# A change to a kernel

A Trainium2 kernel in raw Bass. Each change is traced through the code before it is run; then its result is given, and at the end why.

## The inputs

From the reference program:

~~~python
kernel_name = 'mk_sandwich_d2_jaxref_r8_d1d54d'
~~~

The reference program's inputs, by name, type and shape:

~~~text
L0_attn_x: float32 [2, 512, 512]
L0_attn_w_qkv: float32 [1536, 512]
L0_attn_w_o: float32 [512, 1024]
L0_attn_qc1_w: float32 [1024, 64, 3]
L0_attn_qc1_b: float32 [1024]
L0_attn_qc2_w: float32 [1024, 1024, 3]
L0_attn_qc2_b: float32 [1024]
L0_attn_kc1_w: float32 [256, 64, 3]
L0_attn_kc1_b: float32 [256]
L0_attn_kc2_w: float32 [256, 256, 3]
L0_attn_kc2_b: float32 [256]
L0_attn_key_temp: float32 [1]
L0_ffn_gate_w: int32 [1376, 512]
L0_ffn_gate_s: float32 [1376, 1]
L0_ffn_up_w: int32 [1376, 512]
L0_ffn_up_s: float32 [1376, 1]
L0_ffn_down_w: int32 [512, 1376]
L0_ffn_down_s: float32 [512, 1]
L1_attn_in_proj_w: float32 [18560, 512]
L1_attn_conv_w: float32 [10240, 1, 4]
L1_attn_conv_b: float32 [10240]
L1_attn_dt_bias: float32 [128]
L1_attn_A_log: float32 [128]
L1_attn_D: float32 [128]
L1_attn_norm_w: float32 [8192]
L1_attn_out_proj_w: float32 [512, 8192]
L1_ffn_up: float32 [16, 32, 128]
L1_ffn_down: float32 [16, 128, 32]
L1_ffn_perm: int32 [512]
~~~

## The kernel

This version passes the check below. Parts that the changes do not touch are left out, as marked.

~~~python
from contextlib import ExitStack
import concourse.bass as bass
from concourse import mybir
ALU = mybir.AluOpType
ACT = mybir.ActivationFunctionType
AX = mybir.AxisListType
F32 = mybir.dt.float32
F32R = mybir.dt.float32r
BF16 = mybir.dt.bfloat16
I32 = mybir.dt.int32
P = 128
B, S, D = 2, 512, 512
NT = B * S // P
ZB = S // P
KD = D // P
BANK = 512
LN_EPS = 1e-5
H0, KV0, HD = 16, 4, 64
LAT, KVD = H0 * HD, KV0 * HD
QT, KVT = LAT // P, KVD // P
TAPS = 3
PADT = TAPS - 1
HF = BANK // HD
# ... lines 24 to 41 left out
        self.ps = ctx.enter_context(nc.psum_tensor("ps", [P, 8, BANK], F32))
        self.x = keep("x", [P, NT, D])
        self.ident = keep("ident", [P, P])
        self.half = keep("half", [P, P])
# ... lines 46 to 50 left out
    def sem(self, name):
        self.sems.append(self.nc.alloc_semaphore(name))
        return self.sems[-1]
# ... lines 54 to 66 left out
def product(pe, out, terms):
    for n, (a_hi, a_lo, b_hi, b_lo) in enumerate(terms):
        pe.matmul(out, a_hi, b_hi, start=(n == 0), stop=False)
        pe.matmul(out, a_hi, b_lo, start=False, stop=False)
        last = pe.matmul(out, a_lo, b_hi, start=False, stop=(n == len(terms) - 1))
    return last
def norm_vector(dve, core, s, normed, x_loaded=None, low=None):
# ... lines 74 to 81 left out
    dve.tensor_scalar(core.vare[:, :], core.mv[:, :, 1], LN_EPS, None, ALU.add).then_inc(s.vare, 1)
    dve.wait_ge(s.rstd, 1)
    for t in range(NT):
        if t >= 2:
            dve.wait_ge(s.turned, t - 1)
        dve.tensor_scalar(normed[:, t % 2, :], core.x[:, t, :], core.mv[:, t, 0:1], core.rstd[:, t:t + 1],
                          ALU.subtract, ALU.mult).then_inc(s.normed, 1)
# ... lines 89 to 92 left out
def low_part(dve, core, s, t, low):
    high_of, low_of, low_done = low
    dve.wait_ge(s.xt, t + 1)
    dve.tensor_tensor(low_of(t), core.ps[:, t % 2, :].rearrange("p (k n) -> p k n", k=KD), high_of(t),
                      ALU.subtract).then_inc(low_done, 1)
def norm_pool(pool, core, s):
    pool.wait_ge(s.vare, 1)
    pool.tensor_tensor(core.rstd[:, :], core.vare[:, :], core.half[:, 0:NT], ALU.pow).then_inc(s.rstd, 1)
def norm_tensor(pe, core, s, normed, low_done=None):
# ... lines 102 to 109 left out
def norm_scalar(act, core, s, xt_of):
    for t in range(NT):
        act.wait_ge(s.turned, t + 1)
        act.activation(xt_of(t), core.ps[:, t % 2, :].rearrange("p (k n) -> p k n", k=KD), ACT.Copy).then_inc(s.xt, 1)
# ... lines 114 to 121 left out
def add_vector(dve, core, s, t, src, scaled):
    dve.bn_stats(core.stats[:, t, :], src).then_inc(s.stats, 1)
# ... lines 124 to 126 left out
    dve.tensor_scalar(core.vare[:, t:t + 1], core.mv[:, t, 1:2], LN_EPS, None, ALU.add).then_inc(s.vare, 1)
# ... lines 128 to 130 left out
    dve.tensor_scalar(scaled[:, t % 2, :], src, core.mv[:, t, 0:1], core.rstd[:, t:t + 1],
                      ALU.subtract, ALU.mult).then_inc(s.scaled, 1)
def add_pool(pool, core, s, t, scaled, at=None):
    at = t if at is None else at
    pool.wait_ge(s.vare, t + 1)
    pool.tensor_tensor(core.rstd[:, t:t + 1], core.vare[:, t:t + 1], core.half[:, 0:1], ALU.pow).then_inc(s.rstd, 1)
    pool.wait_ge(s.scaled, t + 1)
    pool.tensor_tensor(core.x[:, at, :], core.x[:, at, :], scaled[:, t % 2, :], ALU.add).then_inc(s.added, 1)
def attention(core, x_in, w_qkv, w_o, w_c1q, w_c1k, b_c1, w_c2q, w_c2k, b_c2q, b_c2k, key_temp,
# ... lines 140 to 146 stand in the diff
            return outer.enter_context(nc.sbuf_tensor(name, shape, dt))
        q_tok = keep("q_tok", [P, NT, H0, HD])
        k_tok = keep("k_tok", [P, NT, KV0, HD])
        v_tok = keep("v_tok", [P, NT, KVD])
        neg = keep("neg", [P, P])
        with ExitStack() as inner:
            def sb(name, shape, dt=F32):
                return inner.enter_context(nc.sbuf_tensor(name, shape, dt))
            q1 = sb("q1", [P, QT, B, 2, 1 + S // 2])
            k1 = sb("k1", [P, KVT, B, PADT + S])
            head_sum = sb("head_sum", [P, 2, B, S])
            w2 = sb("w2", [P, RAWS, TAPS, BANK])
            w2k = sb("w2k", [P, KVT, TAPS, KVD])
            sel = sb("sel", [P, BANK + KVD])
# ... lines 161 to 163 left out
            w1 = q_flat[:, XTN:XTN + NA * TAPS * P].rearrange("p (m t o) -> p m t o", m=NA, t=TAPS)
# ... lines 165 to 174 left out
            w2_loaded = [core.sem(f"a_w2_loaded{i}") for i in range(RAWS)]
# ... lines 176 to 189 left out
            with nc.Block() as blk:
                @blk.sync
                def _(sp):
                    sp.dma_start(core.ident[:, :], c_ident).then_inc(ident_loaded, 16)
                    for i in range(NT // 2):
                        sp.dma_start(x[:, 2 * i:2 * i + 2, :],
                                     x_in[2 * i * P:(2 * i + 2) * P, :].rearrange("(t p) d -> p t d", p=P)).then_inc(x_loaded[i], 16)
                    sp.dma_start(wqkv[:, :, :], w_qkv.rearrange("(k p) o -> p k o", p=P)).then_inc(wqkv_loaded, 16)
                    sp.dma_start(b1[:, :], b_c1).then_inc(b1_loaded, 16)
                    sp.dma_start(w1[:, 0:QT, :, :], w_c1q.rearrange("m p t o -> p m t o")).then_inc(w1_loaded, 16)
                    sp.dma_start(w1[:, QT:NA, :, :], w_c1k.rearrange("m p t o -> p m t o")).then_inc(w1_loaded, 16)
                    sp.dma_start(sel[:, :], c_sel).then_inc(small_loaded, 16)
                    for c in range(RAWS):
                        sp.dma_start(w2[:, c, :, :], w_c2q[0, :, c * TAPS:(c + 1) * TAPS, :]).then_inc(w2_loaded[c], 16)
# ... lines 204 to 206 left out
                def _(pool):
                    pool.memset(core.half[:, :], -0.5).then_inc(half_set, 1)
# ... lines 209 to 215 left out
                def _(dve):
                    norm_vector(dve, core, ln, normed, x_loaded)
                    for m in range(NA):
# ... lines 219 to 221 left out
                        src = pre[:, m % 2, :, PADT:]
                        if first:
                            dve.tensor_copy(acc, src).then_inc(summed, 1)
                        else:
                            dve.wait_ge(summed, m)
                            dve.tensor_tensor(acc, acc, src, ALU.add).then_inc(summed, 1)
# ... lines 228 to 231 left out
                def _(act):
                    norm_scalar(act, core, ln, lambda t: xt[:, :, t // ZB, 1 + (t % ZB) * P:1 + (t % ZB + 1) * P])
                    act.wait_ge(b1_loaded, 16)
                    def store_conv1(m):
                        for b in range(B):
                            act.wait_ge(c1_ready, 2 * m + b + 1)
                            if m < QT:
                                act.activation(q1[:, m, b, :, 1:], ps[:, 4 + b, :].rearrange("p (j e) -> p e j", e=2),
                                               ACT.Identity, bias=b1[:, m:m + 1]).then_inc(c1_done, 1)
                            else:
                                act.activation(k1[:, m - QT, b, PADT:], ps[:, 4 + b, :], ACT.Identity,
                                               bias=b1[:, m:m + 1]).then_inc(c1_done, 1)
                    for m in range(NA):
                        for b in range(B):
# ... lines 246 to 249 left out
                            act.activation(pre[:, m % 2, b, PADT:], ps[:, (2 * m + b) % 4, :], ACT.Copy).then_inc(pre_done, 1)
# ... lines 251 to 254 left out
                def _(pe):
# ... lines 256 to 260 left out
                    def conv1(m):
                        for b in range(B):
# ... lines 263 to 265 left out
                            for tap in range(TAPS):
                                last = pe.matmul(ps[:, 4 + b, :], w1[:, m, tap, :], pre[:, m % 2, b, tap:tap + S],
                                                 start=(tap == 0), stop=(tap == TAPS - 1))
# ... lines 269 to 293 left out
            early.close()
            cos = sb("cos", [P, 2, ZB, HD // 2])
            sin = sb("sin", [P, 2, ZB, HD // 2])
# ... lines 297 to 306 stand in the diff
            rot = sb("rot", [P, 4, HF, HD // 2])
            ss = sb("ss", [P, HF])
# ... lines 309 to 323 stand in the diff
            ss_done = core.sem("a_ss_done")
            ssc_done = core.sem("a_ssc_done")
            rn_done = core.sem("a_rn_done")
            rnt_done = core.sem("a_rnt_done")
            unit_done = core.sem("a_unit_done")
            rot_done = core.sem("a_rot_done")
# ... lines 330 to 364 stand in the diff
                        rope_q(2 * JT + 2 * j + e)
                rope_q(4 * JT)
            with nc.Block() as blk:
                @blk.sync
                def _(sp):
                    with nc.allow_non_contiguous_dma(reason="rope tables, once"):
                        for table, src in ((cos, c_cos), (sin, c_sin)):
                            sp.dma_start(table[:, 0, :, :], src.rearrange("(z p) j -> p z j", p=P)).then_inc(rope_loaded, 16)
                            sp.dma_start(table[:, 1, :, :].rearrange("p (z e) j -> p z (e j)", e=2),
                                         src.rearrange("(z p e) j -> p z (e j)", p=P, e=2)).then_inc(rope_loaded, 16)
                    sp.dma_start(bk[:, :], b_c2k.partition_broadcast(P)).then_inc(rope_loaded, 16)
                    sp.dma_start(bq[:, :], b_c2q.partition_broadcast(P)).then_inc(rope_loaded, 16)
                    sp.dma_start(temp[:, :], key_temp.partition_broadcast(P)).then_inc(rope_loaded, 16)
# ... lines 378 to 386 stand in the diff
                        else:
                            sp.dma_start(w2[:, r % RAWS, 0:TAPS:2, :], taps[:, 0:TAPS:2, :]).then_inc(w2_loaded[r % RAWS], 16)
                @blk.tensor
                def _(pe):
                    pe.wait_ge(small_loaded, 48)
                    for u in range(NK):
# ... lines 393 to 395 left out
                        dst = ps[:, u % 4, 0:KVD]
                        for c in range(KVT):
                            for tap in range(TAPS):
                                pe.matmul(dst, k1[:, c, b, z * P + tap:(z + 1) * P + tap], w2k[:, c, tap, :],
                                          start=(c == 0 and tap == 0), stop=False)
                        pe.matmul(dst, head_sum[:, 0, b, z * P:(z + 1) * P], sel[:, BANK:],
                                  start=False, stop=True).then_inc(c2_ready, 1)
# ... lines 403 to 426 stand in the diff
                                last.then_inc(pass_ready, 1)
                            if c == QT - 1 and closing:
                                for e in range(2):
                                    tokens = head_sum[:, 1, b, half * 2 * P + e:(half + 1) * 2 * P:2]
                                    last = pe.matmul(ps[:, 2 * j + e, :], tokens, sel[:, 0:BANK], start=False, stop=True)
                                last.then_inc(pass_ready, 1)
                    for r in range(NI - TAIL):
                        item(r, range(JT))
                    for j in range(JT):
                        for r in range(NI - TAIL, NI):
                            item(r, [j])
                @blk.vector
                def _(dve):
# ... lines 440 to 469 stand in the diff
                            for e in range(2):
                                dve.scalar_tensor_tensor(out=part(n, j, e), in0=part(n, j, e), scalar=0.5, in1=ps[:, 2 * j + e, :],
                                                         op0=ALU.mult, op1=ALU.add).then_inc(final_done, 1)
                    def first(u):
# ... lines 474 to 476 left out
                        dve.tensor_tensor(raw[:, u % 2, :, :].rearrange("p h d -> p (h d)"), ps[:, u % 4, 0:KVD], bk[:, :],
                                          ALU.add).then_inc(raw_done, 1)
                    def measure(u):
                        kind, n, t, e = units[u]
                        heads = KV0 if kind == "k" else HF
# ... lines 482 to 484 left out
                        dve.tensor_reduce(ss[:, 0:heads], sq[:, 0:heads, :], AX.X, ALU.add).then_inc(ss_done, 1)
# ... lines 486 to 488 left out
                        dve.tensor_scalar(ssc[:, 0:heads], ss[:, 0:heads], 1e-24, 1.0 if kind == "k" else float(HD),
                                          ALU.max, ALU.mult).then_inc(ssc_done, 1)
                    def scale(u):
                        kind, n, t, e = units[u]
                        heads = KV0 if kind == "k" else HF
                        dve.wait_ge(rn_done, u + 1)
                        if kind == "k":
                            dve.tensor_scalar(rnt[:, 0:heads], rn[:, 0:heads], temp[:, 0:1], None, ALU.mult).then_inc(rnt_done, 1)
                            dve.wait_ge(rnt_done, u + 1)
                            src, by = raw[:, u % 2, :, :], rnt
                        else:
                            src, by = q_tok[:, tile_of(t, e), n * HF:(n + 1) * HF, :], rn
                        if u >= 2:
                            dve.wait_ge(rot_done, 4 * (u - 1))
                        dve.tensor_tensor(unit[:, u % 2, 0:heads, :], src, by[:, 0:heads].unsqueeze(2).to_broadcast([P, heads, HD]),
                                          ALU.mult).then_inc(unit_done, 1)
                    def turn(u):
                        kind, n, t, e = units[u]
                        heads = KV0 if kind == "k" else HF
                        dst = k_tok[:, t, :, :] if kind == "k" else q_tok[:, tile_of(t, e), n * HF:(n + 1) * HF, :]
                        dve.wait_ge(rot_done, 4 * (u + 1))
                        dve.wait_ge(unit_done, u + 1)
                        for half, op in ((0, ALU.subtract), (1, ALU.add)):
                            dve.tensor_tensor(dst[:, :, half * HD // 2:(half + 1) * HD // 2], rot[:, 2 * half, 0:heads, :],
                                              rot[:, 2 * half + 1, 0:heads, :], op).then_inc(rope_done, 1)
                    def rope_k():
# ... lines 515 to 524 left out
                    def rope_q(v):
                        u = NK + v
                        if v < 4 * JT:
                            measure(u)
                        if v >= 1:
                            turn(u - 1)
                        if v < 4 * JT:
                            scale(u)
# ... lines 533 to 551 stand in the diff
                            heads, src = KV0, raw[:, u % 2, :, :]
                            act.wait_ge(raw_done, u + 1)
                        else:
                            heads, src = HF, q_tok[:, tile_of(t, e), n * HF:(n + 1) * HF, :]
                            act.wait_ge(final_done, u - NK + 1)
                        if u >= 1:
                            act.wait_ge(ss_done, u)
                        act.activation(sq[:, 0:heads, :], src, ACT.Square).then_inc(sq_done, 1)
                    def rope_k():
                        for u in range(NK):
                            square(u)
                        act.wait_ge(rope_loaded, 16 * 7)
                        act.activation(bq[:, :], bq[:, :], ACT.Copy, scale=2.0).then_inc(bias_twice, 1)
# ... lines 565 to 571 stand in the diff
                        p, n, c = pass_of(r)
# ... lines 573 to 590 stand in the diff
                        pool.wait_ge(ssc_done, u + 1)
                        if u >= 1:
                            pool.wait_ge(unit_done, u)
                        pool.tensor_tensor(rn[:, 0:heads], ssc[:, 0:heads], core.half[:, 0:heads], ALU.pow).then_inc(rn_done, 1)
# ... lines 595 to 597 left out
                        pair = unit[:, u % 2, 0:heads, :].rearrange("p h (j e) -> p h j e", e=2)
                        which, z = (0, t % ZB) if kind == "k" else (1, t % 2 * 2 + e)
# ... lines 600 to 603 left out
                    def rope_k():
# ... lines 605 to 607 left out
                    def rope_q(v):
                        if v < 4 * JT:
                            rope(NK + v)
                    schedule(prepare, rope_k, lambda p, j: None, rope_q)
        with ExitStack() as inner:
            def sb(name, shape, dt=F32):
                return inner.enter_context(nc.sbuf_tensor(name, shape, dt))
            GQ = H0 // KV0
            wo = sb("wo", [P, QT, D])
            k_twice = sb("k_twice", [P, NT, KV0, 2, HD])
            qt = sb("qt", [P, QT, B * S])
# ... lines 619 to 624 left out
            ot = q_tok[:, :, :, :].rearrange("p t h d -> p (t h d)").rearrange("p (f n) -> p f n", f=QT)
# ... lines 626 to 633 left out
            rsum_done = core.sem("a_rsum_done")
            prob_done = core.sem("a_prob_done")
            pt_ready = core.sem("a_pt_ready")
            pt_done = core.sem("a_pt_done")
# ... lines 638 to 644 stand in the diff
            NU = len(units)
            tiles_before = [0]
            for b, z, kv in units:
                tiles_before.append(tiles_before[-1] + z + 1)
            order = [b * ZB + z for b, z, kv in units if kv == 0]
            PV_BANK, OUT_BANK = 6, 7
            NW = QT // KV0
            LAG = 3
            with nc.Block() as blk:
# ... lines 654 to 660 stand in the diff
                        for j in range(TURNS):
                            n = t * TURNS + j
                            if n == TURNS - 1:
# ... lines 664 to 666 left out
                            for i in range(4):
                                if j < TURNS - 1:
                                    src = q_tok[:, t, 8 * j + 2 * i:8 * j + 2 * i + 2, :].rearrange("p h d -> p (h d)")
                                else:
                                    src = k_twice[:, t, i, :, :].rearrange("p e d -> p (e d)")
                                last = pe.transpose(ps[:, n % 4, i * P:(i + 1) * P], src, core.ident[:, :])
                            last.then_inc(turn_ready, 1)
                    pe.wait_ge(turn_done, NT * TURNS)
                    def scores(u):
                        b, z, kv = units[u]
                        wide = (z + 1) * P
                        for i in range(GQ):
                            h = kv * GQ + i
                            at = slice((h % 2) * HD, (h % 2 + 1) * HD)
# ... lines 681 to 706 left out
                    def project(n):
# ... lines 708 to 715 left out
                        for f in range(part * NW, (part + 1) * NW):
                            last = pe.matmul(ps[:, OUT_BANK, :], ot[:, f, t * P:(t + 1) * P], wo[:, f, :],
                                             start=(f == 0), stop=(f == QT - 1))
# ... lines 719 to 730 left out
                def _(act):
                    for t in range(NT):
                        for j in range(TURNS):
                            n = t * TURNS + j
                            at = t // 2 * 2 * P + t % 2
                            dst = qt[:, 4 * j:4 * j + 4, at:at + 2 * P - 1:2] if j < TURNS - 1 else kt[:, :, t * P:(t + 1) * P]
                            act.wait_ge(turn_ready, n + 1)
                            act.activation(dst, ps[:, n % 4, :].rearrange("p (i n) -> p i n", i=4), ACT.Copy).then_inc(turn_done, 1)
                    for u in range(NU + 1):
# ... lines 740 to 751 left out
                        if u >= 1:
                            for k in range(units[u - 1][1] + 1):
# ... lines 754 to 757 left out
                                act.activation(prob_t[:, (u - 1) % 2, k, :, :],
                                               ps[:, 4 + n % 2, :].rearrange("p (i n) -> p i n", i=GQ), ACT.Copy).then_inc(pt_done, 1)
                @blk.vector
                def _(dve):
                    def top(u, i):
# ... lines 763 to 766 left out
                        dve.tensor_tensor(own, own, neg[:, :], ALU.add).then_inc(masked, 1)
# ... lines 768 to 786 left out
                    def add(j):
# ... lines 788 to 792 left out
                    for u in range(NU + KV0 + LAG):
# ... lines 794 to 802 left out
                        if u >= KV0 + LAG and (u - KV0 - LAG) % KV0 == KV0 - 1:
                            add((u - KV0 - LAG) // KV0)
                @blk.gpsimd
                def _(pool):
                    for u in range(NU + KV0 + LAG):
                        if u < NU:
                            b, z, kv = units[u]
                            for i in range(GQ):
                                pool.wait_ge(rsum_done, u * GQ + i + 1)
                                p = prob[:, u % 2, i, 0:(z + 1) * P]
                                pool.tensor_tensor(p, p, rsum[:, u % 2, i:i + 1].to_broadcast([P, (z + 1) * P]),
# ... lines 814 to 821 stand in the diff
    with ExitStack() as inner:
        def sb(name, shape, dt=F32):
            return inner.enter_context(nc.sbuf_tensor(name, shape, dt))
        RING = 3
# ... lines 826 to 831 left out
        w_lo = sb("f_w_lo", [P, RING, 2, KD, P], F32R)
        wd_lo = sb("f_wd_lo", [P, FT, D], F32R)
        w_hi = sb("f_w_hi", [P, RING, 2, KD, P], F32R)
# ... lines 835 to 838 left out
        act_gate = sb("act_gate", [P, 2, BANK])
# ... lines 840 to 845 left out
        wd_loaded, scales_loaded, w_high, w_low, wd_high, wd_low = (core.sem("f_" + n) for n in (
            "wd_loaded", "scales_loaded", "w_high", "w_low", "wd_high", "wd_low"))
# ... lines 848 to 852 left out
        with nc.Block() as blk:
            @blk.sync
            def _(sp):
                def weights(f):
                    if f >= RING:
                        sp.wait_ge(up_ready, B * (f - RING + 1))
                    for i, src in enumerate((w_gate, w_up)):
                        sp.dma_start(w_int[:, f % RING, i, :, :], src[f]).then_inc(w_loaded[f % RING], 16)
                for f in range(RING):
                    weights(f)
                for v, src in ((sg, s_gate), (su, s_up), (sd, s_down.partition_broadcast(P))):
                    sp.dma_start(v[:, :], src).then_inc(scales_loaded, 16)
# ... lines 865 to 868 left out
            def _(dve):
                norm_vector(dve, core, ln, normed, low=(lambda t: xt_hi[:, :, t * P:(t + 1) * P].bitcast(F32),
                                                        lambda t: xt_lo[:, :, t * P:(t + 1) * P], xt_lo_done))
                def cut_weights(f):
                    dve.wait_ge(w_high, f + 1)
                    dve.tensor_tensor(w_lo[:, f % RING, :, :, :], w_int[:, f % RING, :, :, :],
                                      w_hi[:, f % RING, :, :, :].bitcast(F32), ALU.subtract).then_inc(w_low, 1)
                    dve.wait_ge(wd_high, f + 1)
                    dve.tensor_tensor(wd_lo[:, f, :], wd_int[:, f, :], wd_hi[:, f, :].bitcast(F32),
                                      ALU.subtract).then_inc(wd_low, 1)
# ... lines 879 to 889 left out
                def cut_low(t):
# ... lines 891 to 893 left out
                    dve.tensor_tensor(h_lo[:, t % 2, :, :], h[:, :, t * P:(t + 1) * P], h_hi[:, t % 2, :, :].bitcast(F32),
                                      ALU.subtract).then_inc(h_low, 1)
# ... lines 896 to 910 left out
            def _(act):
                def cut_high(f):
                    act.wait_ge(w_loaded[f % RING], 32 * (f // RING + 1))
                    act.activation(w_hi[:, f % RING, :, :, :], w_int[:, f % RING, :, :, :], ACT.Copy).then_inc(w_high, 1)
                    if f == 0:
                        act.wait_ge(wd_loaded, 16)
                    act.activation(wd_hi[:, f, :], wd_int[:, f, :], ACT.Copy).then_inc(wd_high, 1)
# ... lines 918 to 930 left out
                for t in range(NT):
# ... lines 932 to 934 left out
                    act.activation(h_hi[:, t % 2, :, :], h[:, :, t * P:(t + 1) * P], ACT.Copy).then_inc(h_high, 1)
            @blk.tensor
            def _(pe):
                norm_tensor(pe, core, ln, normed, xt_lo_done)
                pe.wait_ge(xt_lo_done, NT)
                for n in range(FT * B):
# ... lines 941 to 944 left out
                    if b == 0:
                        pe.wait_ge(w_low, f + 1)
                    cols = slice(b * S, (b + 1) * S)
# ... lines 948 to 960 left out
def state_space(core, w_conv_in, w_gate_in, w_dt, w_out1, chan_wb, dt_bias, a_log, norm_w, c_keep):
    nc, ps, x = core.nc, core.ps, core.x
# ... lines 963 to 967 left out
    with ExitStack() as outer:
# ... lines 969 to 975 left out
        with ExitStack() as inner:
            def sb(name, shape, dt=F32):
                return inner.enter_context(nc.sbuf_tensor(name, shape, dt))
# ... lines 979 to 1019 left out
            with nc.Block() as blk:
# ... lines 1021 to 1061 left out
                def _(pe):
# ... lines 1063 to 1065 left out
                    for b in range(B):
                        cols = slice(b * S, (b + 1) * S)
# ... lines 1068 to 1089 left out
                def _(dve):
# ... lines 1091 to 1093 left out
                    dve.tensor_tensor(wdt_lo[:, :, :], wdt[:, :, :], wdt_hi[:, :, :].bitcast(F32),
                                      ALU.subtract).then_inc(wdt_cut, 1)
# ... lines 1096 to 1098 left out
                    dve.tensor_scalar(den[:, :], e[:, :], 2.0, None, ALU.add).then_inc(sp_done, 1)
# ... lines 1100 to 1108 left out
                    for i, k in enumerate(range(TERMS - 1, 0, -1)):
                        dve.wait_ge(sp_done, 5 + i)
                        dve.scalar_tensor_tensor(out=poly[:, (i + 1) % 2, :], in0=poly[:, i % 2, :], scalar=1.0 / (2 * k + 1),
                                                 in1=s2[:, :], op0=ALU.add, op1=ALU.mult).then_inc(sp_done, 1)
                    at = (TERMS - 1) % 2
                    dve.wait_ge(sp_done, 4 + TERMS)
                    dve.scalar_tensor_tensor(out=den[:, :], in0=poly[:, at, :], scalar=1.0, in1=s1[:, :],
                                             op0=ALU.add, op1=ALU.mult).then_inc(sp_done, 1)
                    dve.tensor_scalar(rec[:, :], u[:, :], 0.0, None, ALU.max).then_inc(sp_done, 1)
                    dve.wait_ge(sp_done, 6 + TERMS)
                    dve.scalar_tensor_tensor(out=s2[:, :], in0=den[:, :], scalar=2.0, in1=rec[:, :],
                                             op0=ALU.mult, op1=ALU.add).then_inc(sp_done, 1)
# ... lines 1121 to 1127 left out
                    for t in range(NT):
                        dve.tensor_tensor_scan(cum_t[:, t * P:(t + 1) * P], ones[:, :], a_t[:, t * P:(t + 1) * P], 0.0,
                                               ALU.mult, ALU.add).then_inc(cum_done, 1)
# ... lines 1131 to 1139 left out
                    for i in range(2):
                        dve.wait_ge(turned, 5 + i)
                        dve.tensor_tensor(rest[:, i * BANK:(i + 1) * BANK].rearrange("p (t g i) -> p t g i", t=4, g=G1),
                                          ps[:, i, :].rearrange("p (t g i) -> p t g i", t=4, g=G1),
                                          scal[:, CUM, :, 4 * i:4 * i + 4, :].rearrange("p g t i -> p t g i"),
                                          ALU.subtract).then_inc(scal_done, 1)
# ... lines 1146 to 1149 left out
        with ExitStack() as inner:
            def sb(name, shape, dt=F32):
                return inner.enter_context(nc.sbuf_tensor(name, shape, dt))
            RING, MIXES, GATES, YS = 4, 6, 5, 3
# ... lines 1154 to 1208 left out
            def wait(eng, name, g, b, j):
                value = (g * B + b) * PER[name] + j
                if value > 0:
                    eng.wait_ge(s[name], value)
# ... lines 1213 to 1232 left out
            def cols(z):
                return slice(z * P, (z + 1) * P)
            def loads(sp, g, b, k):
# ... lines 1236 to 1240 left out
                def unit(n):
# ... lines 1242 to 1289 left out
            def on_tensor(pe, g, b, k):
# ... lines 1291 to 1329 left out
                def project(bb, i):
# ... lines 1331 to 1333 left out
                    for z in range(ZB):
                        if i == 0:
                            wait(pe, "acc_done", g, bb, z + 1 - ZB)
                        a_hi, a_lo = y_hi[:, i % 2, cols(z)], y_lo[:, i % 2, cols(z)]
# ... lines 1338 to 1404 left out
            def on_scalar(act, g, b, k):
                main = g < G1
                def cut_in(n):
                    act.wait_ge(win_loaded[n % RING], g * (16 * B * CT // RING) + 16 * (n // RING + 1))
                    act.activation(w_in_hi[:, n % RING, :, :], w_in_raw[:, n % RING, :, :], ACT.Copy).then_inc(s["win_high"], 1)
                def cut_gate(bb, i):
                    act.wait_ge(wg_loaded[i % RING], g * (16 * B * GT // RING) + 16 * (bb * GT // RING + i // RING + 1))
                    act.activation(w_g_hi[:, i % RING, :, :], w_g_raw[:, i % RING, :, :], ACT.Copy).then_inc(s["wg_high"], 1)
                def cut_out(f):
# ... lines 1414 to 1416 left out
                    act.activation(w_o_hi[:, f, :], w_o_raw[:, f, :], ACT.Copy, scale=nw[:, f:f + 1]).then_inc(s["wo_high"], 1)
# ... lines 1418 to 1450 left out
                def copy_bt():
                    wait(act, "bt_ready", g, b, 1)
                    act.activation(bt[:, :, :], ps[:, SPARE_C, :].rearrange("p (z n) -> p z n", z=ZB), ACT.Copy).then_inc(s["bt_done"], 1)
                def high(bb, i):
# ... lines 1455 to 1457 left out
                    act.activation(y_hi[:, i % 2, :], y[:, y_at(g, bb, i), :], ACT.Copy).then_inc(s["hi_done"], 1)
# ... lines 1459 to 1490 left out
            def on_vector(dve, g, b, k):
# ... lines 1492 to 1507 left out
                def mean(bb):
                    wait(dve, "sum_ready", g, bb, 1)
                    dve.tensor_scalar(mse[:, :], ps[:, SPARE_D, SUMS:SUMS + ZB], 1.0 / FG, RMS_EPS, ALU.mult, ALU.add).then_inc(s["mse_done"], 1)
# ... lines 1511 to 1523 left out
                def tap(bb, j, n):
# ... lines 1525 to 1530 left out
                    dve.scalar_tensor_tensor(out=to, in0=ps[:, j % 2, 0:S - back], scalar=chan[:, bb % B, j, K1 - 1 - back:K1 - back],
                                             in1=to, op0=ALU.mult, op1=ALU.add).then_inc(s["taps_done"], 1)
                def skip(bb, i):
# ... lines 1534 to 1537 left out
                    dve.scalar_tensor_tensor(out=y[:, y_at(g, bb, i), :], in0=feat[:, i % RING, :], scalar=chan[:, bb % B, i + 2, K1 + 1:K1 + 2],
                                             in1=ps[:, SPARE_D, :], op0=ALU.mult, op1=ALU.add).then_inc(s["skip_done"], 1)
                def carry(bb, i):
                    wait(dve, "st_ready", g, bb, i + 1)
                    wait(dve, "yo_ready", g, bb, i - 1)
                    dve.tensor_copy(state[:, i % 2, 0, :], ps[:, SPARE_C, cols(0)]).then_inc(s["state_first"], 1)
# ... lines 1544 to 1700 left out
        with ExitStack() as inner:
            x_old = inner.enter_context(nc.sbuf_tensor("s_x_old", [P, NT, D], F32))
            scaled = inner.enter_context(nc.sbuf_tensor("s_scaled", [P, NT, D], F32))
            x_back = core.sem("s_x_back")
# ... lines 1705 to 1734 left out
def head_mlp(core, w_up2, w_down2, perm, c_iota, out):
    nc, ps, x = core.nc, core.ps, core.x
    QH = P // DH2
    NB = B * KD
    with ExitStack() as inner:
        def sb(name, shape, dt=F32):
            return inner.enter_context(nc.sbuf_tensor(name, shape, dt))
# ... lines 1742 to 1774 left out
        with nc.Block() as blk:
# ... lines 1776 to 1791 left out
            def _(dve):
# ... lines 1793 to 1813 left out
                def low(t):
                    dve.wait_ge(ln.xt, t + 1)
                    cols = slice(t * P, (t + 1) * P)
# ... lines 1817 to 1990 left out
    for name, src, tiles in (("w_c1q", "L0_attn_qc1_w", QT), ("w_c1k", "L0_attn_kc1_w", KVT)):
# ... lines 1992 to 2048 left out
        core = Core(nc, ctx)
# ... lines 2050 to 2071 left out
~~~

## The check

Each version is built for the chip and then run in the instruction-level simulator with its race detector on. The run must end, and the outputs must be finite and agree with the reference within bounds. A version can fail by a data race, a semaphore race, a deadlock, NaN or inf, wrong values, a read of memory that it has not written, or a refusal by the build. The simulator fills memory that was never written with NaN and refuses most reads of bytes that still belong to an earlier tile.

## Change 1, to the kernel above

~~~diff
--- before.py
+++ after.py
@@ -140,7 +140,7 @@
               c_ident, c_neg, c_sel, c_cos, c_sin):
     nc, ps, x = core.nc, core.ps, core.x
     NA = QT + KVT
-    RAWS, WS, PAIRS, JT = 2, 3, S // 2, NT // 2
+    RAWS, WS, PAIRS, JT = 3, 3, S // 2, NT // 2
     NI = 4 * QT
     with ExitStack() as outer:
         def keep(name, shape, dt=F32):
@@ -297,10 +297,9 @@
             bq = sb("bq", [P, LAT])
             bk = sb("bk", [P, KVD])
             temp = sb("temp", [P, 1])
-            t_hi = sb("t_hi", [P, WS, 2, B, PAIRS], F32R)
-            t_lo = sb("t_lo", [P, WS, 2, B, PAIRS], F32R)
-            w_hi = sb("w_hi", [P, WS, 2, BANK], F32R)
-            w_lo = sb("w_lo", [P, WS, 2, BANK], F32R)
+            tx = sb("tx", [P, WS, 2, B, PAIRS])
+            mixed = sb("mixed", [P, WS, 2, BANK])
+            ends = sb("ends", [P, 2, BANK])
             raw = sb("raw", [P, 2, KV0, HD])
             sq = sb("sq", [P, HF, HD])
             unit = sb("unit", [P, 2, HF, HD])
@@ -309,15 +308,11 @@
             ssc = sb("ssc", [P, HF])
             rn = sb("rn", [P, HF])
             rnt = sb("rnt", [P, HF])
-            x_flat = x[:, :, :].rearrange("p t d -> p (t d)")
-            ends = x_flat[:, 0:2 * BANK].rearrange("p (i n) -> p i n", i=2)
-            mixed = x_flat[:, 2 * BANK:6 * BANK].rearrange("p (i k n) -> p i k n", i=2, k=2)
-            t_raw = x_flat[:, 6 * BANK:8 * BANK].rearrange("p (k b n) -> p k b n", k=2, b=B)
             rope_loaded = core.sem("a_rope_loaded")
             bias_twice = core.sem("a_bias_twice")
-            ends_done, mixed_done, w_high, w_low, t_one, t_two, t_high, t_low, item_done, pass_ready, early_done, part_done, final_done = (
-                core.sem("a_" + name) for name in ("ends_done", "mixed_done", "w_high", "w_low", "t_one", "t_two", "t_high", "t_low",
-                                                   "item_done", "pass_ready", "early_done", "part_done", "final_done"))
+            ends_done, mixed_done, t_one, t_two, item_done, pass_ready, early_done, part_done, final_done = (
+                core.sem("a_" + name) for name in ("ends_done", "mixed_done", "t_one", "t_two", "item_done", "pass_ready",
+                                                   "early_done", "part_done", "final_done"))
             c2_ready = core.sem("a_c2_ready")
             raw_done = core.sem("a_raw_done")
             sq_done = core.sem("a_sq_done")
@@ -330,35 +325,36 @@
             rope_done = core.sem("a_rope_done")
             NK = NT
             units = [("k", 0, t, 0) for t in range(NT)] + [("q", n, j, e) for n in range(2) for j in range(JT) for e in range(2)]
-            INNER = 2 * QT
             def inner_item(r):
-                return r < INNER
+                return r // QT % 2 == 0
+            def inner_before(r):
+                return r // (2 * QT) * QT + min(r % (2 * QT), QT)
             def tile_of(j, e):
                 return j // 2 * ZB + j % 2 * 2 + e
             def part(n, j, e):
                 return q_tok[:, tile_of(j, e), n * HF:(n + 1) * HF, :].rearrange("p h d -> p (h d)")
             def pass_of(r):
-                return r // QT, r // QT % 2, r % QT
+                return r // QT, r // QT // 2, r % QT
             def wait_pass(eng, p, j):
-                if p < 2 and j == JT - 1:
+                if p % 2 == 0 and j == JT - 1:
                     eng.wait_ge(item_done, (p + 1) * QT)
                 else:
-                    eng.wait_ge(pass_ready, (JT - 1) * min(p, 2) + JT * max(p - 2, 0) + j + 1)
+                    eng.wait_ge(pass_ready, (JT - 1) * ((p + 1) // 2) + JT * (p // 2) + j + 1)
             START = 2
-            ROPE_AT = 3 * QT + 2
+            ROPE_AT = 2 * QT + 2
             TAIL = WS
             def schedule(prepare, rope_k, evict, rope_q):
                 for r in range(START):
                     prepare(r)
                 rope_k()
-                for r in range(START, ROPE_AT + 2 * JT):
+                for r in range(START, NI + 2):
                     if r < NI:
                         prepare(r)
                     if r % QT == 1 and QT < r < NI:
                         for j in range(JT):
                             evict(r // QT - 1, j)
-                    if r >= ROPE_AT:
-                        rope_q(r - ROPE_AT)
+                    if r >= ROPE_AT and r % 2 == 0:
+                        rope_q((r - ROPE_AT) // 2)
                 for j in range(JT):
                     evict(3, j)
                     for e in range(2):
@@ -378,9 +374,9 @@
                     for r in range(RAWS, NI):
                         p, n, c = pass_of(r)
                         if inner_item(r - RAWS):
-                            sp.wait_ge(mixed_done, 2 * (r - RAWS + 1))
+                            sp.wait_ge(mixed_done, 2 * inner_before(r - RAWS + 1))
                         else:
-                            sp.wait_ge(w_low, r - RAWS + 1)
+                            sp.wait_ge(item_done, r - RAWS + 1)
                         taps = w_c2q[n, :, c * TAPS:(c + 1) * TAPS, :]
                         if inner_item(r):
                             sp.dma_start(w2[:, r % RAWS, :, :], taps).then_inc(w2_loaded[r % RAWS], 16)
@@ -403,24 +399,24 @@
                     def item(r, tiles):
                         p, n, c = pass_of(r)
                         closing = not inner_item(r)
-                        pe.wait_ge(w_low, r + 1)
-                        pe.wait_ge(t_low, r + 1)
+                        pe.wait_ge(t_one, r + 1)
+                        pe.wait_ge(t_two, r + 1)
+                        if closing:
+                            pe.wait_ge(w2_loaded[r % RAWS], 16 * (r // RAWS + 1))
+                        else:
+                            pe.wait_ge(mixed_done, 2 * inner_before(r + 1))
                         for j in tiles:
                             b, half = divmod(j, 2)
-                            cols = slice(half * P, (half + 1) * P)
                             if c == 0 and p == 0 and j == 0:
                                 pe.wait_ge(raw_done, NK)
-                            if c == 0 and 1 <= p <= 2:
-                                pe.wait_ge(part_done, 2 * (JT * (p - 1) + j + 1))
-                            if c == 0 and p == 3:
+                            if c == 0 and closing:
+                                pe.wait_ge(part_done, 2 * (JT * n + j + 1))
+                            if c == 0 and p == 2:
                                 pe.wait_ge(final_done, 2 * (j + 1))
                             for kind in range(2):
-                                dst = ps[:, 2 * j + kind, :]
-                                a_hi, a_lo = t_hi[:, r % WS, kind, b, cols], t_lo[:, r % WS, kind, b, cols]
-                                pe.matmul(dst, a_hi, w_hi[:, r % WS, kind, :], start=(c == 0), stop=False)
-                                pe.matmul(dst, a_hi, w_lo[:, r % WS, kind, :], start=False, stop=False)
-                                last = pe.matmul(dst, a_lo, w_hi[:, r % WS, kind, :], start=False,
-                                                 stop=(c == QT - 1 and not closing))
+                                taps = w2[:, r % RAWS, 2 * kind, :] if closing else mixed[:, r % WS, kind, :]
+                                last = pe.matmul(ps[:, 2 * j + kind, :], tx[:, r % WS, kind, b, half * P:(half + 1) * P], taps,
+                                                 start=(c == 0), stop=(c == QT - 1 and not closing))
                             if j == JT - 1:
                                 last.then_inc(item_done, 1)
                             elif c == QT - 1 and not closing:
@@ -440,30 +436,23 @@
                     def prepare(r):
                         p, n, c = pass_of(r)
                         even, odd = q1[:, c, :, 0, :], q1[:, c, :, 1, :]
-                        if r >= 1:
-                            dve.wait_ge(t_low, r)
+                        if r >= WS:
+                            dve.wait_ge(item_done, r - WS + 1)
                         if inner_item(r):
-                            dve.tensor_tensor(t_raw[:, 0, :, :], odd[:, :, 0:PAIRS], even[:, :, 1:], ALU.add).then_inc(t_one, 1)
-                            dve.wait_ge(ends_done, r + 1)
-                            if r >= 2:
-                                dve.wait_ge(w_low, r - 1)
+                            dve.tensor_tensor(tx[:, r % WS, 0, :, :], odd[:, :, 0:PAIRS], even[:, :, 1:], ALU.add).then_inc(t_one, 1)
+                            dve.wait_ge(ends_done, inner_before(r + 1))
                             for kind, op in ((0, ALU.add), (1, ALU.subtract)):
-                                dve.tensor_tensor(mixed[:, r % 2, kind, :], ends[:, r % 2, :], w2[:, r % RAWS, 1, :],
+                                dve.tensor_tensor(mixed[:, r % WS, kind, :], ends[:, r % 2, :], w2[:, r % RAWS, 1, :],
                                                   op).then_inc(mixed_done, 1)
-                            src = mixed[:, r % 2, :, :]
                         else:
-                            dve.tensor_tensor(t_raw[:, 0, :, :], even[:, :, 0:PAIRS], even[:, :, 1:], ALU.subtract).then_inc(t_one, 1)
-                            src = w2[:, r % RAWS, 0:TAPS:2, :]
-                        dve.wait_ge(w_high, r + 1)
-                        dve.tensor_tensor(w_lo[:, r % WS, :, :], src, w_hi[:, r % WS, :, :].bitcast(F32),
-                                          ALU.subtract).then_inc(w_low, 1)
+                            dve.tensor_tensor(tx[:, r % WS, 0, :, :], even[:, :, 0:PAIRS], even[:, :, 1:], ALU.subtract).then_inc(t_one, 1)
                     def evict(p, j):
-                        n = p % 2
+                        n = p // 2
                         wait_pass(dve, p, j)
-                        if p < 2:
+                        if p % 2 == 0:
                             both = unit[:, j % 2, :, :].rearrange("p h d -> p (h d)")
                             dve.tensor_tensor(both, ps[:, 2 * j, :], bq[:, n * BANK:(n + 1) * BANK], ALU.add).then_inc(early_done, 1)
-                            dve.wait_ge(early_done, JT * p + j + 1)
+                            dve.wait_ge(early_done, JT * n + j + 1)
                             dve.tensor_tensor(part(n, j, 0), both, ps[:, 2 * j + 1, :], ALU.add).then_inc(part_done, 1)
                             dve.tensor_tensor(part(n, j, 1), both, ps[:, 2 * j + 1, :], ALU.subtract).then_inc(part_done, 1)
                         else:
@@ -533,19 +522,6 @@
                     schedule(prepare, rope_k, evict, rope_q)
                 @blk.scalar
                 def _(act):
-                    def prepare(r):
-                        p, n, c = pass_of(r)
-                        if r >= WS:
-                            act.wait_ge(item_done, r - WS + 1)
-                        act.wait_ge(t_one, r + 1)
-                        act.wait_ge(t_two, r + 1)
-                        act.activation(t_hi[:, r % WS, :, :, :], t_raw[:, :, :, :], ACT.Copy).then_inc(t_high, 1)
-                        if inner_item(r):
-                            act.wait_ge(mixed_done, 2 * (r + 1))
-                            act.activation(w_hi[:, r % WS, :, :], mixed[:, r % 2, :, :], ACT.Copy).then_inc(w_high, 1)
-                        else:
-                            act.wait_ge(w2_loaded[r % RAWS], 16 * (r // RAWS + 1))
-                            act.activation(w_hi[:, r % WS, :, :], w2[:, r % RAWS, 0:TAPS:2, :], ACT.Copy).then_inc(w_high, 1)
                     def square(u):
                         kind, n, t, e = units[u]
                         if kind == "k":
@@ -565,7 +541,7 @@
                     def rope_q(v):
                         if v < 4 * JT:
                             square(NK + v)
-                    schedule(prepare, rope_k, lambda p, j: None, rope_q)
+                    schedule(lambda r: None, rope_k, lambda p, j: None, rope_q)
                 @blk.gpsimd
                 def _(pool):
                     def prepare(r):
@@ -573,18 +549,15 @@
                         even, odd = q1[:, c, :, 0, :], q1[:, c, :, 1, :]
                         if inner_item(r):
                             pool.wait_ge(w2_loaded[r % RAWS], 16 * (r // RAWS + 1))
-                            if r >= 2:
-                                pool.wait_ge(mixed_done, 2 * (r - 1))
+                            if inner_before(r) >= 2:
+                                pool.wait_ge(mixed_done, 2 * inner_before(r) - 2)
                             pool.tensor_tensor(ends[:, r % 2, :], w2[:, r % RAWS, 0, :], w2[:, r % RAWS, 2, :], ALU.add).then_inc(ends_done, 1)
-                        if r >= 1:
-                            pool.wait_ge(t_low, r)
+                        if r >= WS:
+                            pool.wait_ge(item_done, r - WS + 1)
                         if inner_item(r):
-                            pool.tensor_tensor(t_raw[:, 1, :, :], even[:, :, 1:], odd[:, :, 0:PAIRS], ALU.subtract).then_inc(t_two, 1)
+                            pool.tensor_tensor(tx[:, r % WS, 1, :, :], even[:, :, 1:], odd[:, :, 0:PAIRS], ALU.subtract).then_inc(t_two, 1)
                         else:
-                            pool.tensor_tensor(t_raw[:, 1, :, :], odd[:, :, 1:], odd[:, :, 0:PAIRS], ALU.subtract).then_inc(t_two, 1)
-                        pool.wait_ge(t_high, r + 1)
-                        pool.tensor_tensor(t_lo[:, r % WS, :, :, :], t_raw[:, :, :, :], t_hi[:, r % WS, :, :, :].bitcast(F32),
-                                           ALU.subtract).then_inc(t_low, 1)
+                            pool.tensor_tensor(tx[:, r % WS, 1, :, :], odd[:, :, 1:], odd[:, :, 0:PAIRS], ALU.subtract).then_inc(t_two, 1)
                     def rope(u):
                         kind, n, t, e = units[u]
                         heads = KV0 if kind == "k" else HF
@@ -638,7 +611,6 @@
             pv_ready = core.sem("a_pv_ready")
             ot_done = core.sem("a_ot_done")
             wo_ready = core.sem("a_wo_ready")
-            x_back = core.sem("a_x_back")
             ad = AddSems(core, "a_add")
             TURNS = (QT + KV0) // 4
             units = [(b, z, kv) for b in range(B) for z in reversed(range(ZB)) for kv in range(KV0)]
@@ -654,7 +626,6 @@
                 @blk.sync
                 def _(sp):
                     sp.dma_start(wo[:, :, :], w_o.rearrange("(k p) o -> p k o", p=P)).then_inc(wo_loaded, 16)
-                    sp.dma_start(x[:, :, :], x_in.rearrange("(t p) d -> p t d", p=P)).then_inc(x_back, 16)
                 @blk.tensor
                 def _(pe):
                     for t in range(NT):
@@ -814,8 +785,6 @@
                                                    ALU.mult).then_inc(prob_done, 1)
                         if u >= KV0 + LAG and (u - KV0 - LAG) % KV0 == KV0 - 1:
                             j = (u - KV0 - LAG) // KV0
-                            if j == 0:
-                                pool.wait_ge(x_back, 16)
                             add_pool(pool, core, ad, j, scaled, order[j])
 def feed_forward(core, w_gate, w_up, w_down, s_gate, s_up, s_down):
     nc, ps, x = core.nc, core.ps, core.x
~~~

### Trace

1. The diff, hunk by hunk.
 - `RAWS` goes 2 to 3, so `w2` and `w2_loaded` get three slots.
 - `t_hi`, `t_lo`, `w_hi`, `w_lo` (F32R) go. `tx`, `mixed`, `ends` (F32) arrive as own tensors.
 - The views `x_flat`, `ends`, `mixed`, `t_raw` over `x` go, with semaphores `w_high`, `w_low`, `t_high`, `t_low`.
 - `inner_item`, `inner_before`, `pass_of`, `wait_pass` reorder the passes. `ROPE_AT` goes from 26 to 18, with one `rope_q` at every even r.
 - The sync queue's slot waits change, PE `item` becomes one matmul per kind, and DVE `prepare` and `evict` follow the new order.
 - ACT loses `prepare`, and Pool `prepare` loses the low parts.
 - The reload of `x` and `x_back` are removed.

2. Constants: QT = 8, NI = 32, JT = 4, WS = RAWS = 3, NK = 8. Passes p = 0..3 are inner n=0, closing n=0, inner n=1, closing n=1. `inner_before(r)` gives 0..8 for r = 0..8, 8 up to r = 16, and 16 at r = 24. That is the count of inner items below r.

3. Space: `w2` grows by 3*512*4 = 6144 bytes. In the second block 49152 bytes of hi/lo tensors go and 12288 + 12288 + 4096 = 28672 arrive, so that block shrinks by 14336. The first block grows only by 6144; its printed tensors come to about 181 KB of some 208 KiB. This closes.

4. Operands: `tx`, `mixed` and `w2` are F32 on both sides of the matmul, as `pre` and `w1` are in `conv1`. Output `ps[:, 2 * j + kind, :]` is 512 fp32, one bank. Pool touches only SBUF tensors. Legal.

5. Can a `w2` slot be overwritten early? The sync queue at r = 3 waits `mixed_done` >= 2*inner_before(1) = 2, item 0's two mixes. Those mixes follow `ends_done`, so Pool's reads of rows 0 and 2 are over as well. At r = 11 it reuses slot 2 of closing item 8 and waits `item_done` >= 9. At r = 31 it waits `item_done` >= 29, and item 28 lies before the tail. The tail items 29, 30, 31 hold slots 2, 0, 1. `w2_loaded[r % RAWS]` counts 16 per third item and each load follows the use of the previous one, so increments do not mix. Closed.

6. `tx` and `mixed` slots: DVE and Pool at r >= 3 wait `item_done` >= r - 2, so item r-3 has finished; matmuls complete in program order by the Trainium skill's tensor engine page. `ends[:, r % 2, :]`: at r = 16, inner index 8, Pool waits `mixed_done` >= 14, so items 0..6 are mixed and slot 0's last user, item 6, is done. DVE reads `ends` after `ends_done` >= inner_before(r + 1). Closed.

7. PE inputs: `t_one` and `t_two` rise once per item. An inner item also waits `mixed_done` >= 2*inner_before(r + 1), a closing item its own `w2_loaded`. Everything is written before it is read.

8. `wait_pass`: `pass_ready` rises 3, 4, 3, 4 over the passes. For p = 1, 3 + j + 1; p = 2, 7 + j + 1; p = 3, 10 + j + 1; j = 3 of even passes uses `item_done` 8 or 24. All match. PE at r = 8 waits `part_done` 2*(j+1), at r = 24 2*(4+j+1), at r = 16 `final_done` 2*(j+1). These cover both banks' readers. The closing `evict` reads `part` behind PE's wait on `part_done`.

9. Deadlock at the turn of passes? DVE at r = 9 runs `prepare(9)`, needing `item_done` 7, then `evict(0, j)`, needing items up to 7, all prepared. PE item 8 waits for those evictions. r = 17 and r = 25 repeat this. At r = 18 `rope_q(0)` needs `sq_done`, ACT needs `final_done` 1, and `evict(1, 0)` gave it at r = 17. No cycle appears.

10. Removed reload: nothing printed now writes `x` in the block that used it as scratch, and the first block loads it from `x_in`. The residual add in `add_pool` finds the original rows. Closed on the printed lines.

11. The moved rope meets `evict`. The line `both = unit[:, j % 2, :, :].rearrange("p h d -> p (h d)")` makes `unit` scratch for even passes. When does `evict(2, j)` run? In `schedule`, `r % QT == 1` at r = 25. When does `rope_q` run? At r = 18, 20, 22, 24 with v = 0..3, thus before r = 25. Formerly the last scratch eviction was at r = 17 and rope began at r = 26.

12. By hand on DVE at r = 24, v = 3: `measure(11)`, `turn(10)`, `scale(11)`. `turn(10)` waits `rot_done` >= 44, so Pool has finished with `unit[:, 0]`. `scale(11)` writes `unit[:, 1]` and raises `unit_done` to 12. Pool's `rope(11)` then reads it through `pair = unit[:, u % 2, 0:heads, :]`. The only later DVE wait for those reads is `turn(11)`, `rot_done` >= 48, in `rope_q(4)` at r = 26.

13. Between them, at r = 25, DVE runs `prepare(25)` and `evict(2, 0..3)`. Trip j = 0 writes `unit[:, 0]`, free. Trip j = 1 writes `unit[:, 1]` with `dve.tensor_tensor(both, ...)`, and j = 3 does so again. Does any wait order them behind Pool's reads? `prepare(25)` waits `item_done` >= 23 and, being closing, nothing else. `evict(2, 1)` waits `pass_ready` >= 9; `evict(2, 3)` waits `item_done` >= 24. Both lead to PE item 23, which waits `t_two` >= 24, Pool's `prepare(23)`. Pool issues `prepare(23)` before `prepare(24)` and `rope(11)` at r = 24, so that chain says nothing of the rope reads. The `early_done` wait is DVE's own counter. ACT adds none.

14. So the write of `both` into `unit[:, 1]` and Pool's read of unit 11 stand unordered on two engines. If DVE goes first, the q rows of unit 11 are also rotated from wrong data.

15. The slot counts, bank waits and removal of `x_back` hold up. The one fault is the `unit` buffer shared by `evict(2, 1)` and `rope(11)`; the missing order is there on every schedule, while wrong numbers depend on timing. The forecast is a data race on `unit`.

Verdict before the run: it fails with a data race (chance of passing: 5 in 100).

### Result

The version failed with a data race.

~~~text
RaceCondition: Single-core race (core 0)
WRITE(unit) without proper synchronization with prior op READ(unit) which is Pool instruction #111, but this WRITE is only synchronized with Pool instructions through #108.
Prior Instruction I-1957 :  PL TensorTensor out=[dt.float32@rot_set+512:[[1024, 128], [1, 256]]] in=[dt.float32@unit_set+512:[[1024, 128], [2, 256]], dt.float32@sin_set+224:[[256, 128], [0, 8], [1, 32]]] op=AluOpType.mult  update:S[a_rot_done]++1
Current Instruction I-1484 : DVE TensorTensor wait:S[a_pass_ready]>=9 out=[dt.float32@unit_set+512:[[1024, 128], [1, 512]]] in=[dt.float32@ps_set+1024:[[4096, 128], [1, 512]], dt.float32@bq_set+512:[[1024, 128], [1, 512]]] op=AluOpType.add  update:S[a_early_done]++1
~~~

## Trying a fix

Step 13 found this: DVE's write at `unit_set+512`, from `ps_set+1024` after `a_pass_ready` >= 9, is `evict(2, 1)`; Pool #111 is a `rope(11)` read, unordered beyond #108. DVE must wait for `rot_done` 48 before reusing `unit`, inside `evict`, keeping the new schedule.

~~~diff
--- before.py
+++ after.py
@@ -451,4 +451,6 @@
                         wait_pass(dve, p, j)
                         if p % 2 == 0:
+                            if p == 2:
+                                dve.wait_ge(rot_done, 4 * (NK + (3 * QT - ROPE_AT) // 2 + 1))
                             both = unit[:, j % 2, :, :].rearrange("p h d -> p (h d)")
                             dve.tensor_tensor(both, ps[:, 2 * j, :], bq[:, n * BANK:(n + 1) * BANK], ALU.add).then_inc(early_done, 1)
~~~

The count is 4 * (8 + 3 + 1) = 48, the last product of `rope(11)`, so both halves of `unit` are free. DVE raised `unit_done` to 12 at r = 24, and Pool's `prepare(24)` needs only `item_done` 22, so no cycle appears on the printed lines. Pass 0 stays as before. The remaining risk is a second fault in the earlier rope, hidden behind this message or in left-out waits; it looks small. Chance of passing: 88 in 100.

The patched version passed the check.

The run confirms the cause: the simulator now accepts the order between `rope(11)` and the later write, and shows no second fault; the patched version was not run on a chip. The patch cures the fault. It orders slightly more than it must: `evict(2, 0)` writes `unit[:, 0]`, already free, yet waits for 48 too. A wait from j = 1 on, or a separate scratch tensor, would also mend it.

## Why change 1 failed

The rule comes from the message and the code: a write needs a wait, or a chain of waits, that covers every earlier read of the same bytes by another engine.

Before the change, the last scratch eviction was at r = 17 and q rope began at r = 26. Every scratch write came before the q rope in DVE's own program order, so `evict` needed no wait for the q rope's reads.

The chip is at risk too: the Trainium skill's architecture page calls unsynchronised concurrent access a real hazard between independent engines. No run here shows wrong values on a chip.

The trace in hindsight. The forecast was right, and by the real cause. Steps 11 to 13 decided it. Recounted slots, `pass_ready` bases 3, 7, 10, `inner_before` values and rope trips agree with the code. Step 12 is false in one word: it calls `turn(11)` the only later DVE wait for those reads, but `scale(13)` at r = 28 also waits `rot_done` >= 48; `turn(11)` is the first of them, so the forecast stands. Step 3's "about 181 KB" rests partly on declarations left out; tensors with printed shapes give 144032 bytes. Step 13 omits that `scale(11)` waits `rn_done` >= 12, a later Pool point than `prepare(23)`, but it also precedes the rope reads. The four increments of `rope` lie in left-out lines, though the printed waits on `rot_done` step by four. The pass of the patched version, with these schedules unchanged, settles for the simulator the slot, bank and deadlock doubts of steps 5 to 9 and the removed reload.

To carry over. When a change of pass order or start trip makes two phases overlap, list the buffers that one phase borrows as scratch from the other, and find for each borrowed write a wait, direct or through other engines, that covers the other engine's last reads.
